# A change to a kernel

A Trainium2 kernel in raw Bass. Each change is traced through the code before it is run; then its result is given, and at the end why.

## The inputs

From the reference program:

~~~python
kernel_name = 'mk_decoder_postln_d2_seqx_r8_5cd9e2'
~~~

The reference program's inputs, by name, type and shape:

~~~text
x: float32 [32, 64, 128]
ctx_1024: float32 [32, 64, 128]
L0_attn_ln1_g: float32 [128]
L0_attn_ln1_b: float32 [128]
L0_attn_ln2_g: float32 [128]
L0_attn_ln2_b: float32 [128]
L0_attn_W1: float32 [128, 512]
L0_attn_b1: float32 [512]
L0_attn_W2: float32 [512, 128]
L0_attn_b2: float32 [128]
L0_xattn_Wq: float32 [128, 128]
L0_xattn_bq: float32 [128]
L0_xattn_Wk: float32 [128, 128]
L0_xattn_bk: float32 [128]
L0_xattn_Wv: float32 [128, 128]
L0_xattn_bv: float32 [128]
L0_xattn_Wo: float32 [128, 128]
L0_xattn_bo: float32 [128]
L0_ffn_wg: float32 [128, 8]
L0_ffn_w1: float32 [8, 128, 512]
L0_ffn_b1: float32 [8, 512]
L0_ffn_w2: float32 [8, 512, 128]
L0_ffn_b2: float32 [8, 128]
L1_attn_W_write: float32 [128, 128]
L1_attn_W_read: float32 [128, 128]
L1_attn_decay: float32 []
L1_attn_log_alpha: float32 []
L1_xattn_w: float32 [128]
L1_xattn_u: float32 [128]
L1_ffn_attention_mask: float32 [4, 1, 512, 512]
L1_ffn_position_ids: int32 [4, 512]
L1_ffn_router_w: float32 [128, 1]
L1_ffn_router_b: float32 [1]
L1_ffn_wq: float32 [128, 128]
L1_ffn_wk: float32 [128, 128]
L1_ffn_wv: float32 [128, 128]
L1_ffn_wo: float32 [128, 128]
L1_ffn_w1: float32 [128, 512]
L1_ffn_w2: float32 [512, 128]
L1_ffn_ln1: float32 [128]
L1_ffn_ln2: float32 [128]
~~~

## The kernel

This version passes the check below. Parts that the changes do not touch are left out, as marked.

~~~python
from contextlib import ExitStack
import numpy as np
import concourse.bass as bass
from concourse import mybir
F32 = mybir.dt.float32
BF16 = mybir.dt.bfloat16
I32 = mybir.dt.int32
U32 = mybir.dt.uint32
ALU = mybir.AluOpType
ACT = mybir.ActivationFunctionType
AX = mybir.AxisListType.X
B, S, D = 32, 64, 128
T = B * S
P = 128
NT = T // P
NQ = NT // 4
# ... lines 17 to 20 left out
E, TOPK = 8, 2
CAP = TOPK * ((T + E - 1) // E)
CT = CAP // P
LN_EPS = 1e-5
# ... lines 25 to 32 left out
def constants():
# ... lines 34 to 76 left out
    first = ("ident", "band", "window", "npad", "pad_ceiling", "head_of_row")
# ... lines 78 to 85 left out
def build(nc, io):
    with ExitStack() as ctx:
# ... lines 88 to 91 left out
        x_tok = sb("x_tok", [NT, D])
        x_side = sb("x_side", [NT, D])
        work = sb("work", [NT, D])
        xT0 = sb("xT0", [T + 1])
        xT = xT0[:, 1:T + 1]
# ... lines 97 to 110 left out
        stats = sb("stats", [NT, 6])
        mv = sb("mv", [NT, 2])
        var_e = sb("var_e", [NT])
        rstd = sb("rstd", [NT])
# ... lines 115 to 119 left out
        rows = sb("rows", [8, D])
# ... lines 121 to 125 left out
        wo = sb("wo", [D])
        wg = sb("wg", [E])
# ... lines 128 to 153 left out
        ROUTE = {"onehot": 0, "logits": 256, "eq": 384, "gate": 512, "tot": 640, "run": 896, "at": 1152, "m0": 1408,
                 "m1": 1424, "c": 1440, "e": 1456, "square": 1472, "twice": 1488, "plus": 1504,
                 "rank": 384, "row_of": 416, "tile_of": 448}
        place = sb("place", [2, E * CT], I32)
        inside = sb("inside", [3, TOPK * NT * CT])
        told_bf = sb("told_bf", [TOPK * NT, CT, 2], BF16)
# ... lines 160 to 165 stand in the diff
        choice_rows = nc.dram_tensor("choice_rows", (TOPK * T + E * CAP, D), F32, kind="Internal").ap()
        def expert_x(e):
            return q_diag[:, 2 * e:2 * e + 2].rearrange("p t g n -> p (t g) n")
        def expert_y(e):
            return probsT[:, e % 2, 0:512].rearrange("p (t d) -> p t d", d=D)
        def fetched(k, t):
            return x_side[:, t] if k == 0 else k_comp[:, t].rearrange("p g s -> p (g s)")
        with_b2 = routing[:, :].rearrange("p (t d) -> p t d", d=D)
        def route(name, n):
            return routing[:, ROUTE[name]:ROUTE[name] + n]
# ... lines 176 to 201 left out
        def masked(q):
            return scratch[:, (q % 2) * 512:(q % 2 + 1) * 512]
# ... lines 204 to 209 left out
        def con_at(name):
            a, n = CONST_AT[name]
            return con[:, a:a + n]
        ident = con_at("ident")
        COL = {"bq": 0, "bk": 2, "b1": 4, "u": 8, "w": 9, "ln1": 10, "ln2": 11, "router": 12, "decay": 13,
               "log_alpha": 14, "router_b": 15, "ln1_g": 16, "ln1_b": 17, "half_alpha": 18, "log_gamma": 19, "ed": 20, "eg": 21,
               "t": 22, "t2": 23, "t3": 24, "bq_scaled": 25, "router_of": 32}
        def col(name, n=1):
# ... lines 218 to 223 stand in the diff
        s_x = sem("s_x")
        s_k_in = [sem(f"keys_in{q}") for q in range(NQ)]
        s_quad_in = [sem(f"quad_in{q}") for q in range(NQ)]
# ... lines 227 to 231 left out
        s_dve = sem("s_dve")
# ... lines 233 to 235 left out
        def names(stage, *what):
            return {n: sem(f"{stage}_{n}") for n in what}
        class Chain:
            def __init__(self, eng, s):
                self.eng, self.s, self.n = eng, s, 0
            def mark(self, ins):
                self.n += 1
                ins.then_inc(self.s, 1)
                return self.n
            def wait(self, n):
                self.eng.wait_ge(self.s, n)
            def __call__(self, ins):
                self.wait(self.mark(ins))
        def end_stage(eng, n):
            eng.drain().then_inc(stage_end, 1)
            eng.wait_ge(stage_end, 4 * n)
        ATT = ("spread", "scores", "shifted", "exp", "transposed", "evacuated", "weighted", "taken", "max", "pad")
        att = {s: names(s, *ATT[:n]) for s, n in (("self", len(ATT) - 2), ("cross", len(ATT)), ("slots", len(ATT) - 2))}
# ... lines 254 to 264 stand in the diff
        s_mh, s_mhT, s_mo = (sem(n) for n in ("moe_h", "moe_hT", "moe_out"))
        s_norm1 = names("norm1", "summed", "shift")
# ... lines 267 to 273 stand in the diff
        s_lin = names("lin", "w", "w_sb", "consts", "one_plus", "scores", "masked", "v", "v_sb", "read", "taken", "gated", "added")
        s_rec = names("rec", "ready", "rates", "exp", "mult", "sum", "tok", "taken", "scan", "exp_k")
        ln["ln6"]["yT_out"] = s_rec["exp"]
        s_sel = names("sel", "rms", "weights", "chosen", "rows", "sel", "half", "half_sb", "gathered", "unselected", "placed")
# ... lines 278 to 288 left out
        def att_spread(pool, s, n, before=None, after=None, mult=nc.gpsimd.tensor_tensor, first=0):
            hm = con_at("head_of_row")[:, None, :, None].to_broadcast([P, 2, HG, S])
            for i in range(first, n):
                if before:
                    before(i)
                if i >= 2:
                    pool.wait_ge(s["scores"], i - 1)
                mult(k_heads[:, i % 2], k_comp[:, i, :, None, :].to_broadcast([P, 2, HG, S]),
                                        hm, ALU.mult).then_inc(s["spread"], 1)
                if after:
                    after(i)
        def att_pe(pe, s, n, mask_lhs, mask_of, seed, have_q=None, have_v=None, beside=None, also=None, emptied=None, turned_first=(), later=None, fill=(0, 0, 0)):
# ... lines 301 to 321 left out
            def turn(i):
                pe.wait_ge(s["exp"], i + 1)
# ... lines 324 to 363 left out
        def att_act(act, s, n, pad, beside=None, also=None, mask=None):
# ... lines 365 to 369 left out
            for i in range(n):
# ... lines 371 to 378 left out
                nc.scalar.activation(probs[:, i % 2], probs[:, i % 2], ACT.Exp).then_inc(s["exp"], 1)
                if mask and i + 2 < n:
                    nc.scalar.copy(bank[:, 2 * (i % 2) + 1, :].rearrange("p (h k) -> p h k", k=S),
                                   con_at(mask)[:, None, :].to_broadcast([P, 8, S])).then_inc(s["seeded"], 1)
# ... lines 383 to 387 left out
        def att_dve(dve, s, n, pad, link, also=None, beside=None):
            def step(i, j):
# ... lines 390 to 421 left out
                if j is not None:
                    link.wait(have_r)
                    nc.vector.tensor_tensor(work[:, j].rearrange("p (h d) -> p h d", d=HD), o_view(j)[:, :, 0:HD],
                                            r[:, :, None].to_broadcast([P, H, HD]), ALU.mult).then_inc(s["taken"], 1)
# ... lines 426 to 431 left out
        def ln_stats(s, t):
            def f(link):
                link(nc.vector.bn_stats(stats[:, t], work[:, t]))
                nc.vector.bn_aggr(mv[:, t], stats[:, t]).then_inc(s["stats"], 1)
            return f
        def ln_apply(dve, s, t, out):
            dve.wait_ge(s["rstd"], s["quads"] + t // 4 + 1)
            return nc.vector.tensor_scalar(out, work[:, t], mv[:, t, 0:1], rstd[:, t:t + 1], ALU.subtract, ALU.mult)
        def ln_dve(dve, s, link, head, tail, lag=8):
            summed, told = {}, {}
            for t in range(NT + lag):
# ... lines 443 to 447 left out
                if 2 <= t <= NT + 1:
                    link.wait(told[t - 2])
                    nc.vector.bn_aggr(mv[:, t - 2], stats[:, t - 2]).then_inc(s["stats"], 1)
                if t >= lag:
                    tail(t - lag)
        def rstd_of(pool, s, q, link, eps=LN_EPS):
            t = 4 * q
            pool.wait_ge(s["stats"], s["tiles"] + t + 4)
            link(nc.gpsimd.tensor_scalar(var_e[:, t:t + 4], mv[:, t:t + 4, 1], eps, None, ALU.add))
            nc.gpsimd.tensor_tensor(rstd[:, t:t + 4], var_e[:, t:t + 4], neg_half[:, t:t + 4], ALU.pow).then_inc(s["rstd"], 1)
        def ln_pool(pool, s, link, eps=LN_EPS):
            for q in range(NQ):
                rstd_of(pool, s, q, link, eps)
        def keep(bk, n):
            for _ in range(n):
                nc.tensor.matmul(bank[:, bk, :], ident_bf[:, :], mask_bf[:, 0, None, :].to_broadcast([P, 8, S]),
                                 start=True, stop=True)
# ... lines 465 to 472 stand in the diff
                pe.wait_ge(s["y"], s["tiles"] + t + 1)
# ... lines 474 to 480 stand in the diff
        LOADS = ((rows[:, :, :], "rows"), (cols[:, 0:18], "cols"), (aw1[:, :], "L0_attn_W1"),
                 (aw2[:, :, :], "L0_attn_W2"), (wq_own, "wq_own"), (wk[:, :], "wk"), (wv[:, :], "wv"),
                 (wo[:, :], "wo"), (wg[:, :], "L0_ffn_wg"), (ctxT[:, :], "ctxT"), (mw1[:, :, :], "mw1"),
                 (mw2[:, :, :, :], "mw2"), (mb1[:, :, :], "mb1"), (mb2[:, :, :], "mb2"),
# ... lines 485 to 491 stand in the diff
        ROUND = 1.5 * 2.0 ** 23
        CON_FIRST = sum(CONST_AT["head_of_row"])
        @block.sync
        def _(sp):
            sp.dma_start(con[:, 0:CON_FIRST], io["const"][:, 0:CON_FIRST]).then_inc(s_con, 16)
            for q in range(NQ):
# ... lines 498 to 500 left out
                if q == 1:
                    sp.dma_start(x_tok[:, :, :], io["x"]).then_inc(s_x, 16)
# ... lines 503 to 506 left out
            sp.dma_start(choice_rows[0:TOPK * T, :].rearrange("(n p) d -> p n d", p=P),
                         hT[:, 0, 0, None, 0:D].to_broadcast([P, TOPK * NT, D])).then_inc(s_moe["zeroed"], 16)
# ... lines 509 to 511 left out
            for q in range(NQ):
                sp.wait_ge(ln["ln4"]["y"], ln["ln4"]["tiles"] + 4 * q + 4)
                sp.dma_start(token_rows[1 + q * 512:1 + (q + 1) * 512, :].rearrange("(n p) d -> p n d", p=P),
                             x_tok[:, 4 * q:4 * q + 4]).then_inc(s_moe["stored"], 16)
# ... lines 516 to 522 left out
            for q in range(NQ):
                sp.wait_ge(s_sel["unselected"], q + 1)
                sp.dma_start(io["out"][:, 4 * q:4 * q + 4], x_side[:, 4 * q:4 * q + 4]).then_inc(s_out, 16)
# ... lines 526 to 529 left out
        def _(pool):
# ... lines 531 to 539 left out
            def norm1(i):
# ... lines 541 to 543 left out
                if 0 <= t < NT:
                    pool.wait_ge(att["self"]["taken"], t + 1)
                    tt(work[:, t], work[:, t], x_tok[:, t], ALU.add).then_inc(s_norm1["summed"], 1)
# ... lines 547 to 552 left out
                if i % 4 == 2 and 0 <= q < NQ:
# ... lines 554 to 556 left out
                    tt(own, own, rows[:, 4:5].to_broadcast([P, 4, D]), ALU.add).then_inc(s_side, 1)
                    link(tt(x_tok[:, 4 * q:4 * q + 4], x_tok[:, 4 * q:4 * q + 4], rows[:, 3:4].to_broadcast([P, 4, D]), ALU.add))
            att_spread(pool, att["self"], NT, keys_here, norm1)
            for i in range(NT, 2 * NT):
                norm1(i)
            for q in range(NQ):
                if q >= 1:
                    rstd_of(pool, ln["ln3"], q - 1, link)
                rstd_of(pool, ln["ln2"], q, link)
                if q == 1:
                    pool.wait_ge(s_k_free, 1)
                if q >= 2:
                    att_spread(pool, att["cross"], q - 1, first=q - 2)
# ... lines 570 to 585 stand in the diff
            def fetch(e):
                for j in range(CT):
                    nc.gpsimd.indirect_dma_start(
# ... lines 589 to 592 left out
            pool.wait_ge(s_r["slots"], 1)
            for e in range(AHEAD):
                fetch(e)
            pool.wait_ge(s_r["slots"], 2)
# ... lines 597 to 607 left out
            def add_first(q):
                pool.wait_ge(s_lin["gated"], q + 1)
                side = x_side[:, 4 * q:4 * q + 4]
                tt(side, side, x_tok[:, 4 * q:4 * q + 4], ALU.add).then_inc(s_lin["added"], 1)
            def rms_of_all(q):
# ... lines 613 to 618 left out
                tt(w_pos[:, 0:2, r], both[:, :, r], neg_half[:, None, r].to_broadcast([P, 2, 4]), ALU.pow).then_inc(s_sel["rms"], 1)
            def unselected(q):
                pool.wait_ge(ln["ln7"]["y"], 4 * q + 4)
# ... lines 622 to 626 left out
            for w in range(NQ + 2):
# ... lines 628 to 635 left out
                if w >= 2:
                    pool.wait_ge(ln["ln7"]["rstd"], w - 1)
# ... lines 638 to 648 left out
            pool.wait_ge(s["stats"], s["tiles"] + NS)
            link(ts(var_e[:, 0:NS], mv[:, 0:NS, 1], LN_EPS, None, ALU.add))
            tt(rstd[:, 0:NS], var_e[:, 0:NS], neg_half[:, 0:NS], ALU.pow).then_inc(s["rstd"], 1)
            pool.wait_ge(s_out, 16 * NQ)
            pool.wait_ge(s_slot["mask"], 1)
            for g in range(NS):
                pool.wait_ge(s["y"], s["tiles"] + g + 1)
# ... lines 656 to 661 left out
        def _(pe):
            mm, tr = nc.tensor.matmul, nc.tensor.transpose
            def cols4(bk, j, n=P):
                return bank[:, bk, j * n:(j + 1) * n]
# ... lines 666 to 668 left out
            def turn_first():
                pe.wait_ge(att["self"]["shifted"], NT - 1)
                ln_pe(pe, ln["ln1"], 0, x_side, 1)
            def hidden_self(q):
                pe.wait_ge(ln["ln1"]["yT_out"], q + 1)
                for f in range(FC):
                    if q >= 1:
                        pe.wait_ge(s_hT, FC * (q - 1) + f + 1)
                    mm(bank[:, f], aw1[:, f * P:(f + 1) * P], xT[:, q * 512:(q + 1) * 512], start=True, stop=True)\
                        .then_inc(s_h, 1)
            def weights_in(k):
                if k == 1:
                    pe.wait_ge(s_w, 16 * N_W)
                    hidden_self(0)
# ... lines 683 to 688 stand in the diff
                for g in (0, 1):
                    for rg, b in RG_B:
                        at = rg * 64 + g * 32
                        last = mm(bank[rows_of(rg, b), bk, g * 256:(g + 1) * 256], w[:, at:at + 32],
                                  sv[:, :, b, :], start=True, stop=True)
                return last
            def keys_values(q):
# ... lines 696 to 699 left out
                for j in range(8):
                    at = (8 * q + j) * S
                    for h in (0, 1):
                        last = mm(bank[h * 64:(h + 1) * 64, 6, j * 64:(j + 1) * 64], ctxT[:, at:at + S],
                                  wv[:, :].rearrange("p (a h e) -> p a h e", h=2, e=HD)[:, :, h], start=True, stop=True)
                last.then_inc(s_kv, 1)
            for q in range(NQ):
                if q >= 1:
                    hidden_self(q)
# ... lines 709 to 719 stand in the diff
                                  start=f == 0, stop=f == FC - 1)
                    last.then_inc(s_o, 1)
                if q == NQ - 2:
                    ln_pe(pe, ln["ln3"], 0, x_tok)
            def half_queries(q, b):
                sv = xT[:, q * 512:(q + 1) * 512].rearrange("p (t b s) -> p t b s", b=2, s=S)
                for g in (0, 1):
                    last = mm(bank[:, QUERY_BANKS[q][b], g * 256:(g + 1) * 256], wq_own[:, 2 * g + b], sv[:, :, b, :],
# ... lines 728 to 734 stand in the diff
            pe.wait_ge(s_k_free, NQ)
            queries(1)
            def late_queries(i):
                if i == 0:
                    pe.wait_ge(s_q_free, 4)
                    ln_pe(pe, ln["ln3"], 2, x_tok)
# ... lines 741 to 744 left out
                if i in LAST_TILES:
                    pe.wait_ge(att["cross"]["taken"], i - 3)
                if i == LAST_TILES[0]:
                    ln_pe(pe, ln["ln3"], 3, x_tok, 6)
                if i in LAST_TILES[1:]:
# ... lines 750 to 756 stand in the diff
                if i % 4 == 0:
                    pe.wait_ge(s_q_free, 2 * (i // 4) + 2)
# ... lines 759 to 769 stand in the diff
                pe.wait_ge(att["cross"]["taken"], 4 * q + 4)
                for j in range(4):
                    last = tr(cols4(q % 2, j), work[:, 4 * q + j], ident)
                last.then_inc(s_oT, 1)
# ... lines 774 to 803 stand in the diff
            mm(steps, earlier_bf, oh, start=True, stop=False)
            mm(steps[:, :, 1:], later_bf, oh[:, :, 0:TOPK * NT - 1], start=False, stop=True).then_inc(s_r["ranks"], 1)
            keep(2, 16)
            for n in range(TOPK * NT):
                if n % 8 == 0:
                    pe.wait_ge(s_r["hot"], n // 8 + 1)
                if n == 16:
                    pe.wait_ge(s_r["exp"], 1)
                last = mm(bank[:, 4, 0:E * 2 * CT], rank_hot[:, n], slot_hot[:, n].rearrange("p e c -> p (e c)"),
                          start=n == 0, stop=n == TOPK * NT - 1)
            last.then_inc(s_r["found"], 1)
            tr(bank[:, 3, 0:P], wcomb[:, P:2 * P], ident).then_inc(s_lin["w"], 1)
            pe.wait_ge(s_lin["w_sb"], 1)
            mm(bank[:, 2, 0:P], wcomb[:, 0:P], wcomb[:, 2 * P:3 * P], start=True, stop=True).then_inc(s_lin["w"], 1)
            pe.wait_ge(s_lin["w_sb"], 2)
            def turn_in(e):
                pe.wait_ge(s_moe_in[e], 16 * CT)
                if e >= 2:
                    pe.wait_ge(s_moe["xT"], e - 1)
# ... lines 823 to 825 left out
            def hidden(e):
                pe.wait_ge(s_moe["xT"], e + 1)
                for f in range(FC):
                    if e >= 1:
                        pe.wait_ge(s_mhT, FC * (e - 1) + f + 1)
                    mm(bank[:, f], mw1[:, e, f * P:(f + 1) * P], probs[:, e % 2, 0:512], start=True, stop=True).then_inc(s_mh, 1)
# ... lines 832 to 859 left out
            def weights(q):
                if q in (1, 3):
                    pe.wait_ge(s_sel["sel"], q)
                pe.wait_ge(ln["ln7"]["yT_out"], q + 1)
# ... lines 864 to 868 left out
            def spread_places(q):
                pe.wait_ge(s_sel["chosen"], 2 * q + 1)
                if q >= 1:
                    pe.wait_ge(s_sel["sel"], q)
                mm(told_bank, con_at("ones")[0:KEEP], row_slots(q), start=True, stop=True).then_inc(s_sel["rows"], 1)
            def gather_rows(q):
                pe.wait_ge(s_sel["sel"], q + 1)
                pe.wait_ge(s_sel["rms"], q + 1)
                tiles = range(4 * q, 4 * q + 4)
# ... lines 878 to 889 left out
            def gather_facts(q):
# ... lines 891 to 900 left out
                pe.wait_ge(s_sel["chosen"], 2 * q + 2)
# ... lines 902 to 907 left out
            def gather_mask(q):
                pe.wait_ge(s_sel["half_sb"], q + 1)
                if q == 0:
                    pe.wait_ge(ln["ln6"]["yT_out"], NQ)
# ... lines 912 to 916 left out
            def sums(q, fill):
                if q >= 1:
                    pe.wait_ge(s_rec["taken"], q)
                keep(6, fill)
                mm(bank[:, 6], ident, x_tok[:, 4 * q:4 * q + 4].rearrange("p t d -> p (t d)"), start=True, stop=True)
                pe.wait_ge(s_rec["mult"], q + 1)
                for j in range(4):
                    at = 512 + j * P
                    mm(cols4(6, j), probs[:, q % 2, at:at + P], ident, start=False, stop=True, skip_group_check=True)
                pe.wait_ge(s_rec["sum"], q + 1)
                for j in range(4):
                    last = mm(cols4(6, j), probs[:, q % 2, j * P:(j + 1) * P], ident, start=False, stop=True, skip_group_check=True)
                last.then_inc(s_rec["tok"], 1)
            def scores_values(q):
                if q >= 1:
# ... lines 932 to 938 stand in the diff
                last.then_inc(s_lin["scores"], 1)
                for j in range(4):
                    at = (4 * q + j) * P
                    last = mm(cols4(1, j), xT[:, at:at + P], wcomb[:, 3 * P:4 * P], start=True, stop=True)
                last.then_inc(s_lin["v"], 1)
            def reads(q):
                if q >= 1:
                    pe.wait_ge(s_lin["taken"], q)
                keep(2, 1)
                pe.wait_ge(s_lin["masked"], q + 1)
# ... lines 949 to 1017 left out
            att_pe(pe, att["slots"], NS, None, None, False, slot_queries,
                   lambda i: pe.wait_ge(s_slot["values"], 1), fill=(0, 3, 10))
            keep(5, 4)
            pe.wait_ge(att["slots"]["taken"], NS)
# ... lines 1022 to 1049 left out
        def _(act):
            link = Chain(act, s_act)
            A, cp = nc.scalar.activation, nc.scalar.copy
            def norm1(t):
                act.wait_ge(s_norm1["shift"], t // 4 + 1)
# ... lines 1055 to 1059 left out
            def turned1(q, other=None):
                act.wait_ge(ln["ln1"]["yT"], q + 1)
                A(xT[:, q * 512:(q + 1) * 512], bank[:, 7 if other is None else other, :], ACT.Identity, bias=col("ln1_b"),
                  scale=col("ln1_g")).then_inc(ln["ln1"]["yT_out"], 1)
# ... lines 1064 to 1109 left out
            def turned_out(q):
                act.wait_ge(s_oT, q + 1)
                if q >= 2:
                    act.wait_ge(s_wo, q - 1)
                cp(masked(q), bank[:, q % 2]).then_inc(s_oTs, 1)
            def norm_act(name, q):
                if (name, q) in SHIFTS:
                    act.wait_ge(s_shift, SHIFTS.index((name, q)) + 1)
                    for t in range(4 * q, 4 * q + 4):
                        A(x_tok[:, t], work[:, t], ACT.Identity, bias=var_e[:, t:t + 1], scale=rstd[:, t:t + 1])\
                            .then_inc(ln[name]["y"], 1)
            att_act(act, att["cross"], NT, True, lambda: turned_out(0), late_queries_out, mask="window")
            for q in range(1, NQ):
# ... lines 1123 to 1135 stand in the diff
            A(col("t3"), col("log_alpha"), ACT.Exp).then_inc(s_lin["consts"], 1)
            A(col("ed"), col("w"), ACT.Exp, scale=-1.0)
            A(col("eg"), col("w"), ACT.Exp).then_inc(s_rec["rates"], 1)
# ... lines 1139 to 1141 left out
            A(decay[:, :], con_at("decay_steps"), ACT.Exp, scale=col("log_gamma")).then_inc(s_lin["consts"], 1)
            act.wait_ge(s_lin["w"], 1)
            cp(wcomb[:, 2 * P:3 * P], bank[:, 3, 0:P]).then_inc(s_lin["w_sb"], 1)
            act.wait_ge(s_lin["w"], 2)
            cp(wcomb[:, 3 * P:4 * P], bank[:, 2, 0:P]).then_inc(s_lin["w_sb"], 1)
            def input_out(e):
# ... lines 1148 to 1150 left out
                cp(probs[:, e % 2, 0:512], bank[:, 6 + e % 2]).then_inc(s_moe["xT"], 1)
# ... lines 1152 to 1171 left out
            def half_out(q):
                act.wait_ge(s_sel["half"], q + 1)
                cp(half_sb(q), bank[:, 2, 0:P]).then_inc(s_sel["half_sb"], 1)
            act.wait_ge(s_r["slots"], 2)
            gate_second(0)
            gate_second(1)
            for w in range(NQ + 2):
# ... lines 1179 to 1183 left out
                if q >= 0:
                    act.wait_ge(s_rec["tok"], q + 1)
                    cp(work[:, 4 * q:4 * q + 4].rearrange("p t d -> p (t d)"), bank[:, 6]).then_inc(s_rec["taken"], 1)
                q = w
                if q < NQ:
# ... lines 1189 to 1191 left out
                    cp(values_sb(q), bank[:, 1]).then_inc(s_lin["v_sb"], 1)
# ... lines 1193 to 1195 left out
                if 0 <= q < NQ:
                    k = bank[:, 4]
                    act.wait_ge(ln["ln6"]["yT"], q + 1)
# ... lines 1199 to 1203 left out
                    A(rec_b(q, 3), k, ACT.Exp, bias=col("u")).then_inc(s_rec["exp"], 1)
# ... lines 1205 to 1213 left out
            cp(hT_flat[:, 256:512], bank[:, 0, 0:NS * P]).then_inc(s_slot["act"], 1)
# ... lines 1215 to 1228 left out
            cp(k_comp[:, 0:NS].rearrange("p t g n -> p (t g n)"), bank[:, 7, 4 * S:]).then_inc(s_slot["keys"], 1)
            att_act(act, att["slots"], NS, False)
            act.wait_ge(s_slot["pe"], 4)
            cp(hT_flat[:, 0:256], bank[:, 7, 0:256]).then_inc(s_slot["act"], 1)
            act.wait_ge(s_slot["pe"], 6)
            cp(hT_flat[:, 256:512], bank[:, 0, 0:256]).then_inc(s_slot["act"], 1)
# ... lines 1235 to 1238 left out
        def _(dve):
            link = Chain(dve, s_dve)
            tt, ts, stt, cp = nc.vector.tensor_tensor, nc.vector.tensor_scalar, nc.vector.scalar_tensor_tensor, nc.vector.tensor_copy
            dve.wait_ge(s_con, 16)
            cp(ident_bf[:, :], ident).then_inc(s_setup, 1)
            a = CONST_AT["band"][0]
            cp(mask_bf[:, :, :].rearrange("p a n -> p (a n)"), con[:, a:a + 2 * S]).then_inc(s_setup, 1)
            s1, told = ln["ln1"], {}
            def norm1(i):
# ... lines 1248 to 1252 left out
                if 0 <= t < NT:
                    link.wait(told[t])
                    nc.vector.bn_aggr(mv[:, t], stats[:, t]).then_inc(s1["stats"], 1)
                q = (i - 12) // 4
                if i % 4 == 0 and 0 <= q < NQ:
                    r = slice(4 * q, 4 * q + 4)
                    dve.wait_ge(s1["rstd"], q + 1)
                    stt(var_e[:, r], mv[:, r, 0], -1.0, rstd[:, r], ALU.mult, ALU.mult).then_inc(s_norm1["shift"], 1)
# ... lines 1261 to 1263 left out
            att_dve(dve, att["self"], NT, False, link, norm1)
            for i in range(NT + 3, NT + 11):
                norm1(i)
# ... lines 1267 to 1272 stand in the diff
                for t in tiles:
                    link.wait(summed[t % 4])
                    n.append(link.mark(nc.vector.bn_stats(stats[:, t], work[:, t])))
                for t in tiles:
                    link.wait(n[t % 4])
                    nc.vector.bn_aggr(mv[:, t], stats[:, t]).then_inc(s["stats"], 1)
            def sum_quad(q):
                tiles = range(4 * q, 4 * q + 4)
                dve.wait_ge(s_side, q + 1)
                dve.wait_ge(s_o, 4 * q + 4)
                told_quad(ln["ln2"], q, [link.mark(tt(work[:, t], bank[:, 4, (t % 4) * P:(t % 4 + 1) * P],
                                                      with_b2[:, t], ALU.add)) for t in tiles])
                dve.wait_ge(ln["ln2"]["stats"], 4 * q + 4)
                return [link.mark(stt(work[:, t], work[:, t], mv[:, t, 0:1], rows[:, 2], ALU.subtract, ALU.mult)) for t in tiles]
            def second_norm(q, centred):
                tiles = range(4 * q, 4 * q + 4)
                dve.wait_ge(ln["ln2"]["rstd"], q + 1)
# ... lines 1290 to 1294 left out
            def third_norm(q):
                if q == 0:
                    dve.wait_ge(s1["y"], NT)
                for t in range(4 * q, 4 * q + 4):
                    ln_apply(dve, ln["ln3"], t, x_tok[:, t]).then_inc(ln["ln3"]["y"], 1)
            def values_out(q):
                dve.wait_ge(s_kv, q + 1)
                for b in (0, 1):
                    r = slice(64 * b, 64 * b + 64)
                    last = tt(v_pair[r, 8 * q:8 * q + 8, :, b * (HD + 1):b * (HD + 1) + HD],
                              bank[r, 6].rearrange("p (j a e) -> p j a e", a=H // 2, e=HD),
                              rows[r, 5].rearrange("p (a h e) -> p a h e", h=2, e=HD)[:, None, :, b]
                              .to_broadcast([64, 8, H // 2, HD]), ALU.add)
# ... lines 1308 to 1313 stand in the diff
                if q < NQ - 1:
                    second_norm(q, centred)
            def last_norms(i):
                if i == 0:
# ... lines 1318 to 1343 stand in the diff
                return ap[:, :, None].to_broadcast([P, NT, E])
            cp(row_index_bf[:, :], con_at("row_index"))
            cp(earlier_bf, con_at("earlier_row"))
            ts(later_bf, con_at("earlier_row"), -1.0, 1.0, ALU.mult, ALU.add)
# ... lines 1348 to 1369 stand in the diff
            dve.wait_ge(s_r["ranks"], 1)
            link(nc.vector.tensor_tensor_scan(run, con_at("scan_carry"), bank[:, 0, 0:256], 0.0, ALU.mult, ALU.add))
            v_at = at.rearrange("p (n e) -> p n e", e=E)
            link(tt(v_at, run.rearrange("p (e n) -> p n e", e=E), chosen_bf[:, :, :], ALU.mult))
            link(nc.vector.tensor_reduce(rank, v_at, AX, ALU.add))
            link(ts(tile_of, rank, 0.5 - P / 2, 1.0 / P, ALU.add, ALU.mult))
            link(ts(tile_of, tile_of, ROUND, ROUND, ALU.add, ALU.subtract))
            stt(row_of, tile_of, float(-P), rank, ALU.mult, ALU.add).then_inc(s_r["rows"], 1)
            held = inside[:, 1].rearrange("p (n j) -> p n j", j=CT)
            link(tt(held, tile_of[:, :, None].to_broadcast([P, n, CT]),
# ... lines 1380 to 1385 stand in the diff
                          told_bf[:, r].rearrange("p n j c -> p n (j c)")[:, :, None, :].to_broadcast([P, 8, E, 2 * CT]), ALU.mult)
                if c < 2:
                    last = tt(rank_hot[:, r], row_index_bf[:, None, :].to_broadcast([P, 8, P]),
                              row_of[:, r, None].to_broadcast([P, 8, P]), ALU.is_equal)
                if c == 3:
                    dve.wait_ge(s_r["rows"], 2)
                    last = ts(rank_hot[:, r], rank_hot[:, r], 0.0, None, ALU.is_equal)
                last.then_inc(s_r["hot"], 1)
            a, late, own = route("tot", E * CT), route("run", E * CT), route("at", E * CT)
            dve.wait_ge(s_r["found"], 1)
            link(nc.vector.tensor_reduce(a, bank[:, 4, 0:E * 2 * CT].rearrange("p (s c) -> p s c", c=2), AX, ALU.add))
            link(ts(late, a, float(T + 1), float(-T), ALU.is_ge, ALU.mult))
# ... lines 1398 to 1403 stand in the diff
            link(tt(route("m1", NT), route("e", NT), route("m0", NT), ALU.mult))
            valid = route("logits", n)
            link(ts(valid, rank, float(CAP), None, ALU.is_lt))
            tt(route("m0", n), route("m0", n), valid, ALU.mult).then_inc(s_r["slots"], 1)
# ... lines 1408 to 1411 left out
            link(tt(decay[:, :], decay[:, :], con_at("causal"), ALU.mult))
# ... lines 1413 to 1424 left out
            for e in range(E):
# ... lines 1426 to 1433 left out
                tt(expert_y(e), bank[:, 4 + e % 2].rearrange("p (t d) -> p t d", d=D),
                   mb2[:, e:e + 1].to_broadcast([P, 4, D]), ALU.add).then_inc(s_moe["out"], 1)
# ... lines 1436 to 1440 left out
            def quad(ap, q):
                return ap[:, 4 * q:4 * q + 4]
            def told(s, q, n=None):
# ... lines 1444 to 1446 left out
                for t in range(4 * q, 4 * q + 4):
                    link.wait(marks[t % 4])
                    nc.vector.bn_aggr(mv[:, t], stats[:, t]).then_inc(s["stats"], 1)
            def norm(name, q):
# ... lines 1451 to 1455 left out
                for t in range(4 * q, 4 * q + 4):
                    ln_apply(dve, s, t, x_tok[:, t]).then_inc(s["y"], 1)
# ... lines 1458 to 1469 left out
            def mask_scores(q):
# ... lines 1471 to 1473 left out
                tt(masked(q).rearrange("p (t n) -> p t n", n=P), bank[:, 0].rearrange("p (t n) -> p t n", n=P),
                   decay[:, None, :].to_broadcast([P, 4, P]), ALU.mult).then_inc(s_lin["masked"], 1)
# ... lines 1476 to 1481 left out
            def recurrence(q):
# ... lines 1483 to 1493 left out
                dve.wait_ge(s_rec["exp"], q + 1)
# ... lines 1495 to 1498 left out
            def choose(q):
# ... lines 1500 to 1504 left out
                tt(split(row_slots(q)), spread3(row_at(q)), split(con_at("row_slots")[0:KEEP]), ALU.mult).then_inc(s_sel["chosen"], 1)
                ts(row_facts(q)[:, KEEP:], row_best(q), row_best(q)[:, KEEP - 1:KEEP], None, ALU.is_gt).then_inc(s_sel["chosen"], 1)
            def select(q):
                dve.wait_ge(s_sel["rows"], q + 1)
                at = 16 * KEEP * q
                tt(sel_pad[:, at:at + 16 * KEEP].rearrange("p (t f c) -> p t f c", f=4, c=2 * KEEP)[:, :, 0::3, :],
                   told_bank.rearrange("p (t f c) -> p t f c", f=2, c=2 * KEEP),
                   con_at("own_pos")[:, None, None, :].to_broadcast([P, 2, 2, 2 * KEEP]), ALU.is_equal).then_inc(s_sel["sel"], 1)
# ... lines 1513 to 1625 left out
            for g in range(NS):
                link.wait(m[g])
                nc.vector.bn_aggr(mv[:, g], stats[:, g]).then_inc(s["stats"], 1)
            dve.wait_ge(s["rstd"], s["quads"] + 1)
            for g in range(NS):
                ts(slot_out[:, g], work[:, g], mv[:, g, 0:1], rstd[:, g:g + 1], ALU.subtract, ALU.mult).then_inc(s["y"], 1)
            end_stage(dve, 1)
def lay_out(i):
# ... lines 1634 to 1650 left out
    a["rows"] = np.tile(np.stack([f(n) for n in ("L0_attn_ln1_g", "L0_attn_ln1_b", "L0_attn_ln2_g", "L0_attn_ln2_b",
                                                 "L0_attn_b2", "L0_xattn_bv", "L0_xattn_bo", "L0_xattn_bo")])[None], (P, 1, 1))
    one = lambda n: np.broadcast_to(f(n).reshape(1, 1), (P, 1))
# ... lines 1654 to 1697 left out
~~~

## The check

Each version is built for the chip and then run in the instruction-level simulator with its race detector on. The run must end, and the outputs must be finite and agree with the reference within bounds. A version can fail by a data race, a semaphore race, a deadlock, NaN or inf, wrong values, a read of memory that it has not written, or a refusal by the build. The simulator fills memory that was never written with NaN and refuses most reads of bytes that still belong to an earlier tile.

## Change 1, to the kernel above

~~~diff
--- before.py
+++ after.py
@@ -160,6 +160,12 @@
         chosen_bf = sb("chosen_bf", [TOPK * NT, E], BF16)
         told_flat = told_bf[:, :, :, :].rearrange("p n j c -> p (n j c)")
         earlier_bf, later_bf = told_flat[:, 0:P], told_flat[:, P:2 * P]
+        PW = P + E
+        inside_flat = inside[:, :, :].rearrange("p a n -> p (a n)")
+        with_x, with_o = inside_flat[:, 0:PW], inside_flat[:, PW:2 * PW]
+        logit_bias = inside_flat[:, 2 * PW:2 * PW + E]
+        wo_turned = told_flat.bitcast(F32)
+        bo_turned = chosen_bf[:, :, :].rearrange("p n e -> p (n e)").bitcast(F32)
         rank_hot = scratch[:, :].bitcast(BF16).rearrange("p (n r) -> p n r", r=P)
         slot_hot = probs[:, 0].bitcast(BF16).rearrange("p (n e c) -> p n e c", e=E, c=2 * CT)
         token_rows = nc.dram_tensor("token_rows", (1 + T, D), F32, kind="Internal").ap()
@@ -218,6 +224,11 @@
             return cols[:, COL[name]:COL[name] + n]
         bank = ctx.enter_context(nc.psum_tensor("bank", [P, 8, 512], F32))
         told_bank = bank[:, 7, 0:S]
+        def projection(q):
+            b = 2 + 2 * (q % 2)
+            return bank[:, b:b + 2, 0:2 * PW].rearrange("p a (t n) -> p a t n", n=PW)
+        def tiles22(ap):
+            return ap.rearrange("p (a t) n -> p a t n", t=2)
         def row_bank(q):
             return bank[0:KEEP, 3 if q == 2 else 7, 0:S]
         s_con = sem("s_con")
@@ -254,11 +265,11 @@
         att["self"]["seeded"], att["cross"]["seeded"] = sem("self_seeded"), sem("cross_seeded")
         LNS = ("stats", "rstd", "y", "yT", "yT_out")
         norm_sems = names("norm", *LNS)
-        ln = {s: {**norm_sems, "tiles": NT * i, "quads": NQ * i}
+        ln = {s: {**norm_sems, "tiles": NT * i, "quads": NQ * i, "turns": NQ * (i - (i > 2))}
               for i, s in enumerate(("ln1", "ln3", "ln4", "ln5", "ln8"))}
-        ln["ln2"] = {**names("norm2", "stats", "rstd"), "tiles": 0, "quads": 0}
-        ln["ln6"] = {**names("ln6", *LNS[:-1]), "tiles": 0, "quads": 0}
-        ln["ln7"] = {**names("ln7", *LNS), "tiles": 0, "quads": 0}
+        ln["ln2"] = {**names("norm2", "stats", "rstd"), "tiles": 0, "quads": 0, "turns": 0}
+        ln["ln6"] = {**names("ln6", *LNS[:-1]), "tiles": 0, "quads": 0, "turns": 0}
+        ln["ln7"] = {**names("ln7", *LNS), "tiles": 0, "quads": 0, "turns": 0}
         ln["ln1"]["banks"] = ln["ln3"]["banks"] = (7,)
         ln["ln5"]["banks"], ln["ln6"]["banks"], ln["ln7"]["banks"] = (3,), (4,), (5,)
         s_h, s_hT, s_o = (sem(n) for n in ("ffn_h", "ffn_hT", "ffn_out"))
@@ -267,7 +278,7 @@
         s_side, s_shift = sem("s_side"), sem("s_shift")
         s_kv, s_q, s_v_free, s_k_free, s_q_free = (sem(n) for n in ("s_kv", "s_q", "s_v_free", "s_k_free", "s_q_free"))
         s_oT, s_oTs, s_wo = sem("s_oT"), sem("s_oTs"), sem("s_wo")
-        s_r = names("route", "logits", "chosen", "ranks", "gap", "exp", "slots", "rows", "hot", "found")
+        s_r = names("route", "logits", "chosen", "ranks", "gap", "exp", "slots", "rows", "hot", "found", "fold", "folded")
         s_moe = names("experts", "zeroed", "stored", "turned", "xT", "out")
         s_moe_in = [sem(f"moe_in{e}") for e in range(E)]
         s_moe_st = [sem(f"moe_placed{i}") for i in (0, 1)]
@@ -465,8 +476,8 @@
         def ln_pe(pe, s, quad, src, other=None, fill=0):
             banks = s.get("banks", (6, 7))
             bk = banks[quad % len(banks)] if other is None else other
-            if s["quads"] + quad >= len(banks):
-                pe.wait_ge(s["yT_out"], s["quads"] + quad + 1 - len(banks))
+            if s["turns"] + quad >= len(banks):
+                pe.wait_ge(s["yT_out"], s["turns"] + quad + 1 - len(banks))
             keep(bk, fill)
             for j in range(4):
                 t = 4 * quad + j
@@ -474,7 +485,7 @@
                 last = nc.tensor.transpose(bank[:, bk, j * P:(j + 1) * P], src[:, t], ident)
             last.then_inc(s["yT"], 1)
         def ln_act(act, s, quad, other=None):
-            act.wait_ge(s["yT"], s["quads"] + quad + 1)
+            act.wait_ge(s["yT"], s["turns"] + quad + 1)
             banks = s.get("banks", (6, 7))
             nc.scalar.copy(xT[:, quad * 512:(quad + 1) * 512],
                            bank[:, banks[quad % len(banks)] if other is None else other, :]).then_inc(s["yT_out"], 1)
@@ -485,7 +496,7 @@
                  (wcomb[:, 0:2 * P], "w_read_write"), (seq_mask[:, :, :], "seq_mask"), (pos_i[:, :], "pos"),
                  (fqkv[:, :], "fqkv"), (fwo[:, :], "L1_ffn_wo"), (fw1[:, :], "L1_ffn_w1"), (fw2[:, :, :], "fw2"))
         N_W = len(LOADS) + 1
-        SHIFTS = [("ln4", 0), ("ln4", 1), ("ln5", 2), ("ln7", 0), ("ln5", 3), ("ln7", 1)]
+        SHIFTS = [("ln4", 0), ("ln4", 1), ("ln4", 2), ("ln4", 3), ("ln5", 2), ("ln7", 0), ("ln5", 3), ("ln7", 1)]
         LAST_BANKS = (5, 6, 7, 4)
         LAST_TILES = (6, 7, 8)
         AHEAD = 4
@@ -570,16 +581,15 @@
             def cross_keys(i):
                 if i % 4 == 0:
                     pool.wait_ge(s_k_free, i // 4 + 1)
-            def add_bo(i):
+            def last_rstd(i):
                 if i == 2:
                     rstd_of(pool, ln["ln3"], NQ - 1, link)
-                q = i - 8
-                if 0 <= q < NQ:
-                    pool.wait_ge(ln["ln3"]["y"], ln["ln3"]["tiles"] + 4 * q + 4)
-                    tt(x_side[:, 4 * q:4 * q + 4], x_tok[:, 4 * q:4 * q + 4], rows[:, 6:7].to_broadcast([P, 4, D]),
-                       ALU.add).then_inc(s_side, 1)
-            att_spread(pool, att["cross"], NT, cross_keys, add_bo, first=2)
-            ln_pool(pool, ln["ln4"], link)
+            att_spread(pool, att["cross"], NT, cross_keys, last_rstd, first=2)
+            for q in range(NQ):
+                if q == NQ - 1:
+                    pool.wait_ge(s_oTs, NQ + 1)
+                    tt(work[:, NT - 4:NT], work[:, NT - 4:NT], rows[:, 6:7].to_broadcast([P, 4, D]), ALU.add).then_inc(s_side, 1)
+                rstd_of(pool, ln["ln4"], q, link)
             pool.wait_ge(s_r["rows"], 1)
             tt(rank_hot[:, 24:32], row_index_bf[:, None, :].to_broadcast([P, 8, P]),
                route("row_of", TOPK * NT)[:, 24:32, None].to_broadcast([P, 8, P]), ALU.subtract).then_inc(s_r["rows"], 1)
@@ -683,6 +693,9 @@
             att_pe(pe, att["self"], NT, ident_bf[:, :], mb(0), True,
                    lambda i: pe.wait_ge(s_q_in[i // 4], 16), lambda i: pe.wait_ge(s_quad_in[i // 4], 16),
                    weights_in, later=turn_first, fill=(8, 2, 8))
+            mm(bank[:, 4, 0:E], con_at("ones"), wg[:, :], start=True, stop=True)
+            tr(bank[:, 4, P:2 * P], wo[:, :], ident)
+            tr(bank[:, 4, 2 * P:3 * P], rows[:, 6], ident).then_inc(s_r["fold"], 1)
             pe.wait_ge(att["self"]["taken"], NT)
             def project(w, src, bk, q):
                 sv = src[:, q * 512:(q + 1) * 512].rearrange("p (t b s) -> p t b s", b=2, s=S)
@@ -709,11 +722,17 @@
                 if q + 1 < NQ:
                     ln_pe(pe, ln["ln1"], q + 1, x_side)
                 keys_values(q)
+                if q == 0:
+                    pe.wait_ge(s_r["folded"], 1)
+                    mm(bank[:, 4, 3 * P:3 * P + E], wo_turned, with_x[:, P:], start=True, stop=True)
+                    mm(bank[:, 4, 3 * P + E:3 * P + 2 * E], bo_turned, with_x[:, P:], start=True, stop=True).then_inc(s_r["fold"], 1)
                 if q == NQ - 1:
                     ln_pe(pe, ln["ln3"], 1, x_tok)
                 pe.wait_ge(s_hT, FC * q + FC)
                 if q >= 1:
                     pe.wait_ge(ln["ln2"]["stats"], 4 * q)
+                else:
+                    pe.wait_ge(s_r["folded"], 2)
                 for j in range(4):
                     for f in range(FC):
                         last = mm(cols4(4, j), hT[:, q % 2, f, j * P:(j + 1) * P], aw2[:, f],
@@ -728,7 +747,7 @@
                               start=True, stop=True)
                 last.then_inc(s_q, 1)
             def queries(q):
-                pe.wait_ge(ln["ln3"]["yT_out"], ln["ln3"]["quads"] + q + 1)
+                pe.wait_ge(ln["ln3"]["yT_out"], ln["ln3"]["turns"] + q + 1)
                 half_queries(q, 0)
                 half_queries(q, 1)
             queries(0)
@@ -750,7 +769,7 @@
                     half_queries(3, i - LAST_TILES[1])
             def last_emptied(i):
                 if i == LAST_TILES[0]:
-                    pe.wait_ge(ln["ln3"]["yT_out"], ln["ln3"]["quads"] + NQ)
+                    pe.wait_ge(ln["ln3"]["yT_out"], ln["ln3"]["turns"] + NQ)
                 else:
                     pe.wait_ge(s_q_free, 2 * (NQ - 1) + i - LAST_TILES[0])
             def cross_queries(i):
@@ -759,11 +778,6 @@
                 if i == 1:
                     pe.wait_ge(s_k_free, NQ)
                     pe.wait_ge(s_v_free, NQ)
-            def logits(q):
-                pe.wait_ge(ln["ln4"]["yT_out"], ln["ln4"]["quads"] + q + 1)
-                for t in range(4 * q, 4 * q + 4):
-                    last = mm(bank[:, 0, t * E:(t + 1) * E], xT[:, t * P:(t + 1) * P], wg[:, :], start=True, stop=True)
-                return last
             def turn_out(q):
                 if q >= 2:
                     pe.wait_ge(s_oTs, q - 1)
@@ -774,30 +788,35 @@
             def project_out(q):
                 pe.wait_ge(s_oTs, q + 1)
                 for j in range(4):
-                    last = mm(cols4(2 + q, j), masked(q)[:, j * P:(j + 1) * P], wo[:, :], start=True, stop=True)
+                    last = mm(projection(q)[:, j // 2, j % 2], masked(q)[:, j * P:(j + 1) * P], with_o, start=False, stop=True,
+                              skip_group_check=True)
                 last.then_inc(s_wo, 1)
+            def residual(q):
+                if q >= 2:
+                    pe.wait_ge(s_r["logits"], q - 1)
+                for j in range(4):
+                    t = 4 * q + j
+                    mm(projection(q)[:, j // 2, j % 2], xT[:, t * P:(t + 1) * P], with_x, start=True, stop=False,
+                       skip_group_check=True)
             def beside(k):
                 pe.wait_ge(att["cross"]["shifted"], NT - 1 + k)
                 if k == 0:
                     turn_out(0)
                     turn_out(1)
                 else:
+                    residual(0)
                     project_out(0)
             att_pe(pe, att["cross"], NT, ident_bf[:, :], mb(1), True, cross_queries, beside=beside,
                    also=late_queries, emptied=last_emptied, turned_first=LAST_TILES)
+            residual(1)
             project_out(1)
             turn_out(2)
+            residual(2)
             project_out(2)
             turn_out(3)
+            residual(3)
             project_out(3)
-            for q in range(NQ):
-                ln_pe(pe, ln["ln4"], q, x_tok, fill=(2, 2, 3, 3)[q])
-                if q == 0:
-                    pe.wait_ge(s_oTs, NQ)
-                else:
-                    logits(q - 1)
-            logits(NQ - 1).then_inc(s_r["logits"], 1)
-            keep(2, 12)
+            keep(6, 16)
             pe.wait_ge(s_r["chosen"], 1)
             steps = bank[:, 0, 0:256].rearrange("p (e n) -> p e n", e=E)
             oh = chosen_bf[:, :, :].rearrange("p n e -> p e n")
@@ -932,7 +951,7 @@
                     pe.wait_ge(s_lin["masked"], q)
                     pe.wait_ge(s_lin["v_sb"], q)
                 keep(0, 2)
-                pe.wait_ge(ln["ln5"]["yT_out"], ln["ln5"]["quads"] + q + 1)
+                pe.wait_ge(ln["ln5"]["yT_out"], ln["ln5"]["turns"] + q + 1)
                 for j in range(4):
                     at = (4 * q + j) * P
                     last = mm(cols4(0, j), xT0[:, at:at + P], xT[:, at:at + P], start=True, stop=True)
@@ -1123,13 +1142,15 @@
                 turned_out(q)
             norm_act("ln4", 0)
             norm_act("ln4", 1)
-            for q in range(NQ):
-                ln_act(act, ln["ln4"], q)
+            act.wait_ge(s_wo, NQ)
+            cp(tiles22(work[:, NT - 4:NT]), projection(NQ - 1)[:, :, :, 0:P]).then_inc(s_oTs, 1)
+            norm_act("ln4", 2)
             act.wait_ge(s_r["rows"], 1)
             for n in range(16, 24):
                 off = link.mark(A(rank_hot[:, n], row_index_bf[:, :], ACT.Square, bias=route("row_of", TOPK * NT)[:, n:n + 1], scale=-1.0))
             link.wait(off)
             A(rank_hot[:, 16:24], rank_hot[:, 16:24], ACT.Relu, bias=con_at("ones")[:, 0:1], scale=-1.0).then_inc(s_r["exp"], 1)
+            norm_act("ln4", 3)
             act.wait_ge(s_r["gap"], 1)
             A(route("e", NT), route("e", NT), ACT.Exp).then_inc(s_r["exp"], 1)
             link(A(col("t"), col("decay"), ACT.Exp, scale=-1.0))
@@ -1267,6 +1288,12 @@
             for b in (0, 1):
                 at = COL["bq_scaled"] + 2 * b
                 ts(cols[:, at:at + 2], cols[:, 0:2], con_at("own_half")[:, b:b + 1], HD ** -0.5, ALU.mult, ALU.mult)
+            dve.wait_ge(s_r["fold"], 1)
+            stt(with_x[:, P:], bank[:, 4, 0:E], -1.0 / P, wg[:, :], ALU.mult, ALU.add)
+            cp(wo_turned, bank[:, 4, P:2 * P])
+            cp(bo_turned, bank[:, 4, 2 * P:3 * P]).then_inc(s_r["folded"], 1)
+            cp(with_x[:, 0:P], ident)
+            cp(with_o[:, 0:P], wo[:, :])
             def told_quad(s, q, summed):
                 tiles = range(4 * q, 4 * q + 4)
                 n = []
@@ -1308,6 +1335,10 @@
                 last.then_inc(s_v_free, 1)
             for q in range(NQ):
                 values_out(q)
+                if q == 0:
+                    dve.wait_ge(s_r["fold"], 2)
+                    cp(with_o[:, P:], bank[:, 4, 3 * P:3 * P + E])
+                    cp(logit_bias, bank[:, 4, 3 * P + E:3 * P + 2 * E]).then_inc(s_r["folded"], 1)
                 centred = sum_quad(q)
                 if q >= 1:
                     third_norm(q - 1)
@@ -1318,26 +1349,24 @@
                     second_norm(NQ - 1, centred)
                 if i == 2:
                     third_norm(NQ - 1)
+            bo4 = rows[:, 6:7].to_broadcast([P, 4, D])
+            def logits(q):
+                lq = route("logits", NT * E).rearrange("p (t e) -> p t e", e=E)[:, 4 * q:4 * q + 4]
+                return tt(tiles22(lq), projection(q)[:, :, :, P:], tiles22(logit_bias[:, None, :].to_broadcast([P, 4, E])), ALU.add)
             def projected(q):
                 r = slice(4 * q, 4 * q + 4)
                 dve.wait_ge(s_wo, q + 1)
-                dve.wait_ge(s_side, NQ + q + 1)
-                n = link.mark(tt(work[:, r], bank[:, 2 + q].rearrange("p (t n) -> p t n", n=P), x_side[:, r], ALU.add))
+                n = link.mark(tt(tiles22(work[:, r]), projection(q)[:, :, :, 0:P], tiles22(bo4), ALU.add))
+                logits(q).then_inc(s_r["logits"], 1)
                 told_quad(ln["ln4"], q, [n] * 4)
             att_dve(dve, att["cross"], NT, True, link, last_norms, beside=lambda: projected(0))
             def shift(s, q):
                 r = slice(4 * q, 4 * q + 4)
                 dve.wait_ge(s["rstd"], s["quads"] + q + 1)
                 stt(var_e[:, r], mv[:, r, 0], -1.0, rstd[:, r], ALU.mult, ALU.mult).then_inc(s_shift, 1)
-            for q in range(1, NQ + 1):
-                if q < NQ:
-                    projected(q)
-                if q <= 2:
-                    shift(ln["ln4"], q - 1)
-                    continue
-                dve.wait_ge(ln["ln4"]["y"], ln["ln4"]["tiles"] + 8)
-                for t in range(4 * q - 4, 4 * q):
-                    ln_apply(dve, ln["ln4"], t, x_tok[:, t]).then_inc(ln["ln4"]["y"], 1)
+            for q in (1, 2):
+                projected(q)
+                shift(ln["ln4"], q - 1)
             def v3(name):
                 return route(name, NT * E).rearrange("p (t e) -> p t e", e=E)
             def over_e(ap):
@@ -1348,22 +1377,23 @@
             lg, eq = v3("logits"), v3("eq")
             first = con_at("first_choice")[:, None, :].to_broadcast([P, NT, E])
             one = chosen_bf[:, :, :].rearrange("p (k t) e -> p k t e", k=2)
-            dve.wait_ge(s_r["logits"], 1)
-            seen = bank[:, 0, 0:NT * E].rearrange("p (t e) -> p t e", e=E)
+            shift(ln["ln4"], 2)
+            dve.wait_ge(s_wo, NQ)
+            link(logits(NQ - 1))
             for k in (0, 1):
                 m, c = route("m%d" % k, NT), route("c", NT)
-                link(nc.vector.tensor_reduce(m, seen, AX, ALU.max))
-                link(tt(eq, seen, over_e(m), ALU.is_equal))
+                link(nc.vector.tensor_reduce(m, lg, AX, ALU.max))
+                link(tt(eq, lg, over_e(m), ALU.is_equal))
                 link(tt(eq, eq, first, ALU.mult))
                 link(nc.vector.tensor_reduce(c, eq, AX, ALU.max))
                 last = tt(one[:, k], eq, over_e(c), ALU.is_equal)
                 if k == 0:
                     link(last)
-                    link(stt(lg, one[:, 0], -3e38, seen, ALU.mult, ALU.add))
-                    seen = lg
+                    link(stt(lg, one[:, 0], -3e38, lg, ALU.mult, ALU.add))
                 else:
                     last.then_inc(s_r["chosen"], 1)
-            tt(route("e", NT), route("m1", NT), route("m0", NT), ALU.subtract).then_inc(s_r["gap"], 1)
+            dve.wait_ge(s_side, NQ + 1)
+            told_quad(ln["ln4"], NQ - 1, [link.n] * 4)
             n = TOPK * NT
             run, at = route("run", 256), route("at", 256)
             rank, row_of, tile_of = route("rank", n), route("row_of", n), route("tile_of", n)
@@ -1380,6 +1410,7 @@
                     con_at("slot_tile")[:, None, :].to_broadcast([P, n, CT]), ALU.is_equal))
             ts(told_bf[:, :, :, 0], held, con_at("row_from_1"), None, ALU.mult)
             link(tt(told_bf[:, :, :, 1], held, con_at("pair_base")[:, :, None].to_broadcast([P, n, CT]), ALU.mult))
+            shift(ln["ln4"], 3)
             for c in range(n // 8):
                 r = slice(8 * c, 8 * c + 8)
                 last = tt(slot_hot[:, r], chosen_bf[:, r, :, None].to_broadcast([P, 8, E, 2 * CT]),
@@ -1398,6 +1429,8 @@
             tt(place[:, 0], late, a, ALU.add).then_inc(s_r["slots"], 1)
             link(stt(own, a, 1.0, con_at("spare"), ALU.is_lt, ALU.mult))
             stt(place[:, 1], a, -1.0, own, ALU.add, ALU.add)
+            link(tt(route("e", NT), route("m1", NT), route("m0", NT), ALU.subtract))
+            tt(route("e", NT), route("e", NT), rstd[:, :], ALU.mult).then_inc(s_r["gap"], 1)
             dve.wait_ge(s_r["exp"], 2)
             link(ts(route("m0", NT), route("e", NT), 1.0, None, ALU.add))
             link(nc.vector.reciprocal(route("m0", NT), route("m0", NT)))
~~~

### Trace

1. The diff, in order.
 - Names: PW = 136. `with_x`, `with_o` and `logit_bias` are placed over `inside`; `wo_turned` lies over `told_bf` and `bo_turned` over `chosen_bf`.
 - `projection(q)`: banks 2,3 or 4,5, two 136-column tiles per bank.
 - `ln`: "turns" replaces "quads" for the `yT`/`yT_out` counts.
 - `s_r` gains "fold" and "folded".
 - `SHIFTS` gains ln4 quads 2 and 3.
 - Pool: `add_bo` goes; it adds bo to the last quad of `work` and interleaves the ln4 rstd.
 - PE: fold matmuls in bank 4; `residual` plus an accumulating `project_out`; the ln4 transposes and logits matmuls go; `keep(6, 16)`.
 - ACT: `ln_act` for ln4 goes; a copy of projection(3) and `norm_act` for quads 2 and 3 come.
 - DVE: folding copies, `logits(q)`, routing on `lg`, gap scaled by `rstd`.

2. Sizes of the overlays. `inside` has 3 * 32 * 4 = 384 floats, and 2*136 + 8 = 280 are used. `told_bf` has 32*4*2 = 256 bf16, which is 128 floats; `chosen_bf` has 32*8 = 256 bf16, also 128 floats. Both transposed operands fit exactly.

3. Turn counts. Indices are ln1 0, ln3 1, ln4 2, ln5 3, ln8 4, so turns are 0, 4, 8, 8, 12. ln4 no longer increments `yT` or `yT_out`, so ln5 beginning at 8 is right. With `banks = (3,)`, quad 0 of ln5 waits for `yT_out` >= 8, which ln1 and ln3 supply. No deadlock comes from here.

4. Fold. PE writes bank 4 columns 0:8, 128:256 and 256:384, incrementing `fold` to 1. DVE waits `fold` 1, writes `with_x[:, P:]`, `wo_turned` and `bo_turned`, then `folded` = 1. PE waits for that, writes columns 384:400, and `fold` becomes 2; DVE copies both and `folded` becomes 2. PE waits for `folded` 2 before the quad-0 `aw2` matmuls reuse bank 4. The starting use of bank 4, ahead of `pe.wait_ge(att["self"]["taken"], NT)`, depends on attention bank lines that are left out; nothing printed shows a conflict. The start flags clear bits inside the bank, but none of these matmuls accumulates, so data stays intact.

5. Are the folded weights right? `with_x` is the identity beside wg minus its column mean, so x @ `with_x` gives x and the centred logits. `with_o` is wo beside wo @ centred wg. Routing on unscaled logits keeps the order because rstd is positive, and the gap is later multiplied by `rstd[:, :]`, which `shift(ln["ln4"], 3)` has waited for. The arithmetic is sound provided x and the attention term are really summed.

6. The sum in PSUM. `residual(q)` runs four matmuls into `projection(q)[:, j // 2, j % 2]` with `start=True, stop=False`. For q = 0, j = 0 writes bank 2 columns 0:136; j = 1 writes bank 2 columns 136:272; j = 2 and j = 3 do the same in bank 3. `project_out` then runs the four with `start=False`.
 Does the start of j = 1 leave tile 0 alone? The Trainium skill's PSUM page states that a `first_mm` matmul clears the written bits of the whole 2 KiB bank in the quadrants it writes, whichever columns it names. So:
 - after j = 0: bits set on 0:136;
 - after j = 1: bits clear on 0:136, set on 136:272; tile 0's data remains;
 - `project_out` j = 0, flags 0: bits clear, so it overwrites 0:136 with the attention product alone;
 - `project_out` j = 1: bits set, so it adds.
 Tile 0 therefore loses x and its part of the logits; tile 1 is right. In bank 3 tile 2 is lost the same way.

7. Does anything restore it? All four residual matmuls of a quad precede all four of `project_out` in each call pair: `residual(0)` then `project_out(0)`, and so on to quad 3. `skip_group_check=True` silences the check on open groups without changing the bits. In contrast, `sums` opens bank 6 with one whole-bank start matmul and then adds with `start=False`. `projected` adds only bo, and `logits` only `logit_bias`; x is added nowhere else since `add_bo` went. So tiles 0, 2, 4, ... 14 lack the residual: eight of sixteen. The numbers stay finite.

8. Bank reuse. `residual(2)` waits `s_r["logits"]` >= 1, incremented by DVE after both its reads of banks 2,3; `residual(3)` waits 2 for banks 4,5. Reuse of bank 4 by the rank matmuls comes after `hot`, which DVE issues after `dve.wait_ge(s_side, NQ + 1)`, itself after the ACT copy's `s_oTs` = 5. Those are ordered.

9. Reads of projection(3). ACT waits `s_wo` NQ and copies columns 0:P of banks 4,5; DVE waits the same `s_wo` NQ and reads columns P:. No line orders these two, and the PSUM page counts simultaneous reads by two engines of one bank and quadrant as a collision on hardware. Whether the detector counts a read against a read is not shown; no bytes are written by either, so this stays a possible second fault.

10. Norm order. DVE shifts ln4 quads 0, 1, 2, 3, matching the first four entries of `SHIFTS`. ACT issues `norm_act` 0 to 3 in that order, so the `y` counts 36, 40, 44, 48 fit the store loop. ACT's `gap` wait follows quad 3, and DVE waits `exp` 2 before ln5 work, so ln5 increments of `y` follow. Pool's bo add waits `s_oTs` 5, and DVE's stats wait `s_side` 5. These counts close.

11. Weighing. The cleared bits in step 6 act on every schedule: half of the tiles feed LN4, routing and everything after without their residual, far beyond rounding. The unordered pair of reads in step 9 is only possible as a reported fault. The forecast is a run that ends with finite but wrong outputs.

Verdict before the run: it gives wrong values (chance of passing: 4 in 100).

### Result

The version failed with a data race.

~~~text
PsumBankConflict: PSUM bank conflict (core 0): DVE READ(bank) and the earlier Activation READ(bank) both use PSUM bank 4, partitions 0-31, and nothing orders them: the earlier instruction is Activation instruction #185 and engine DVE is only synchronized with Activation instructions through #176.
Prior Instruction I-3582 : ACT TensorCopy wait:S[s_wo]>=4 out=[dt.float32@work_set+1536:[[2048, 128], [1, 512]]] in=[dt.float32@bank_set+2048:[[4096, 128], [512, 2], [136, 2], [1, 128]]]  update:S[s_oTs]++1
Current Instruction I-4678 : DVE TensorTensor wait:S[s_wo]>=4 out=[dt.float32@routing_set+352:[[2048, 128], [1, 32]]] in=[dt.float32@bank_set+2176:[[4096, 128], [512, 2], [136, 2], [1, 8]], dt.float32@inside_set+272:[[384, 128], [0, 2], [0, 2], [1, 8]]] op=AluOpType.add  update:S[s_dve]++1
~~~

## Trying a fix

Step 9 found this: Activation #185 is the `work` copy, I-4678 is `logits(NQ - 1)`; both wait only for `s_wo` >= 4, and the message names bank 4, partitions 0-31. Step 6's bit clearing lies in the same banks and is mended too, by closing each tile's sum first.

~~~diff
--- before.py
+++ after.py
@@ -788,9 +788,4 @@
             def project_out(q):
                 pe.wait_ge(s_oTs, q + 1)
-                for j in range(4):
-                    last = mm(projection(q)[:, j // 2, j % 2], masked(q)[:, j * P:(j + 1) * P], with_o, start=False, stop=True,
-                              skip_group_check=True)
-                last.then_inc(s_wo, 1)
-            def residual(q):
                 if q >= 2:
                     pe.wait_ge(s_r["logits"], q - 1)
@@ -799,4 +794,7 @@
                     mm(projection(q)[:, j // 2, j % 2], xT[:, t * P:(t + 1) * P], with_x, start=True, stop=False,
                        skip_group_check=True)
+                    last = mm(projection(q)[:, j // 2, j % 2], masked(q)[:, j * P:(j + 1) * P], with_o, start=False, stop=True,
+                              skip_group_check=True)
+                last.then_inc(s_wo, 1)
             def beside(k):
                 pe.wait_ge(att["cross"]["shifted"], NT - 1 + k)
@@ -805,15 +803,11 @@
                     turn_out(1)
                 else:
-                    residual(0)
                     project_out(0)
             att_pe(pe, att["cross"], NT, ident_bf[:, :], mb(1), True, cross_queries, beside=beside,
                    also=late_queries, emptied=last_emptied, turned_first=LAST_TILES)
-            residual(1)
             project_out(1)
             turn_out(2)
-            residual(2)
             project_out(2)
             turn_out(3)
-            residual(3)
             project_out(3)
             keep(6, 16)
@@ -1380,4 +1374,5 @@
             shift(ln["ln4"], 2)
             dve.wait_ge(s_wo, NQ)
+            dve.wait_ge(s_oTs, NQ + 1)
             link(logits(NQ - 1))
             for k in (0, 1):
~~~

Four `turned_out` copies and the `work` copy bring `s_oTs` to 5, so DVE reads only after ACT. That copy needs ln4 shifts 0 and 1, already issued by DVE: no cycle. Each residual matmul is now followed by its tile's projection, so a later start clears only finished sums. What remains is an unordered access further on, or a routing choice flipped by the folded logits' rounding; passing is more likely than not. Chance of passing: 70 in 100.

The patched version passed the check.

The run confirms that the two readers are now ordered and that the outputs agree; it was not run on a chip. The patch cures the fault. It gives up two overlaps: DVE's last logits and the routing behind them wait for ACT's copy, and a quad's residual matmuls no longer come before the `s_oTs` wait. The accumulation hunks were not tested alone, so the run does not prove them needed.

## Why change 1 failed

The deciding rule is in the message and on the Trainium skill's PSUM page: two engines must not use one bank and quadrant at once, reads against reads included, and disjoint columns do not help. A shared producer count orders each reader after PE and neither after the other. Before the change DVE alone read the projection sums, in banks 2 to 5, and DVE alone read the logits, in bank 0. On a chip, reads that overlap raise `PSUM_COLLISION` and mostly return wrong data; the failing code permits that overlap.

The trace in hindsight. Step 9 found the exact pair but left it "a possible second fault", because "no bytes are written by either". It assumed that read against read might not count, though the PSUM page it cited includes such reads. The two identical waits on `s_wo`, with no line that orders these two reads, were enough to decide it.

Step 11 then ranked wrong values first as certain. Outputs are compared only after a run that ends, whereas the unordered pair stops it earlier.

Steps 6 and 7 hold by the PSUM page, but that consequence was not run to an output. The patched version lacks it: `project_out` follows each tile's `start=True` matmul with that tile's `start=False` matmul, so the next start in the bank clears bits that no later matmul of that quad needs.

To carry over. When a change gives two engines reads of one PSUM bank and 32-partition quadrant behind the same producer count, look for waits that order one reader after the other, directly or through other engines, even if their columns are disjoint.
